# A change to a kernel

A Trainium2 kernel in raw Bass. Each change is traced through the code before it is run; then its result is given, and at the end why.

## The inputs

From the reference program:

~~~python
kernel_name = 'mk_gnn_ffn_d2_gnn_r16_6b0e25'
~~~

The reference program's inputs, by name, type and shape:

~~~text
x: float32 [1250, 768]
src: int32 [40000]
dst: int32 [40000]
L0_gnn_W1s: float32 [768, 768]
L0_gnn_b1s: float32 [768]
L0_gnn_W1d: float32 [768, 768]
L0_gnn_b1d: float32 [768]
L0_gnn_attn1: float32 [8, 96]
L0_gnn_ln1_w: float32 [768]
L0_gnn_ln1_b: float32 [768]
L0_gnn_Wos: float32 [768, 768]
L0_gnn_bos: float32 [768]
L0_gnn_Wod: float32 [768, 768]
L0_gnn_bod: float32 [768]
L0_gnn_attno: float32 [1, 768]
L0_gnn_lno_w: float32 [768]
L0_gnn_lno_b: float32 [768]
L0_ffn_phi: float32 [768, 32, 32]
L0_ffn_scale: float32 [1]
L0_ffn_w1: float32 [32, 768, 192]
L0_ffn_b1: float32 [32, 192]
L0_ffn_w2: float32 [32, 192, 768]
L0_ffn_b2: float32 [32, 768]
L1_gnn_W1: float32 [768, 768]
L1_gnn_b1: float32 [768]
L1_gnn_W2: float32 [768, 768]
L1_gnn_b2: float32 [768]
L1_ffn_router_w: float32 [768, 8]
L1_ffn_router_b: float32 [8]
L1_ffn_w1: float32 [8, 768, 1152]
L1_ffn_b1: float32 [8, 1152]
L1_ffn_w2: float32 [8, 1152, 768]
L1_ffn_b2: float32 [8, 768]
~~~

## The kernel

This version passes the check below. Parts that the changes do not touch are left out, as marked.

~~~python
from contextlib import ExitStack
import concourse.bass as bass
from concourse import mybir
ALU = mybir.AluOpType
ACT = mybir.ActivationFunctionType
AX = mybir.AxisListType
# ... lines 7 to 12 stand in the diff
ROWS = NB * P
LAST = NODES - (NB - 1) * P
KD = D // P
EDGES = 40000
UN = 4
GROUPS = -(-EDGES // (P * UN))
TILES = GROUPS * UN
VISITS = GROUPS + NB - 1
QT = TILES // 4
HALF = D // 2
NEG = -1.0e30
NO_NODE = 4096
HEADS = 8
BANK = 512
ds = bass.ds
def bcast(ap, axis, n):
    new = ap.unsqueeze(axis)
    shape = list(new.shape)
    shape[axis] = n
    return new.broadcast_to(shape)
class Chain:
    def __init__(self, eng, sem):
        self.eng, self.sem, self.base, self.i, self.per, self.n = eng, sem, 0, None, 0, 0
    def loop(self, i, per):
        self.base += self.n
        self.i, self.per, self.n = i, per, 0
    def end(self, times):
        assert self.n == self.per, (self.n, self.per)
        self.base += self.per * times
        self.i, self.n = None, 0
# ... lines 43 to 45 left out
        at = self.base + self.n
# ... lines 47 to 57 left out
    def sb(self, name, shape, dt=F32):
        return self.enter_context(self.nc.sbuf_tensor(f"{self.name}_{name}", shape, dt))
    def ps(self, name, shape):
        return self.enter_context(self.nc.psum_tensor(f"{self.name}_{name}", shape, F32))
    def sem(self, name):
        self.sems.append(self.nc.alloc_semaphore(f"{self.name}_{name}"))
        return self.sems[-1]
def blk(t, b):
    return t[:, ds(b, 1), :].squeeze(1)
# ... lines 67 to 69 left out
    chain.eng.nop(nofuse=True)
    chain(nc.vector.bn_aggr(mv, st[:]))
def layer_norms(nc, dve, chain, H, X, W, weight=None, bias=None):
# ... lines 73 to 90 left out
        self.val, self.root, self.rstd, self.sq = (c.sb(x, [P, NB]) for x in ("val", "root", "rstd", "sq"))
        self.s_val, self.s_root, self.n, self.m = c.sem("val"), c.sem("root"), 0, 0
def inverse_roots(nc, dve, chain, W, val, root, out):
    W.n += 1
    dve.sem_inc(W.s_val, 1)
    dve.wait_ge(W.s_root, W.n)
    chain(nc.vector.reciprocal(out[:], root[:]))
    chain(nc.vector.tensor_tensor(W.sq[:], out[:], out[:], ALU.mult))
    chain(nc.vector.tensor_tensor(W.sq[:], W.sq[:], val[:], ALU.mult))
    chain(nc.vector.tensor_scalar(W.sq[:], W.sq[:], -0.5, 1.5, ALU.mult, ALU.add))
    chain(nc.vector.tensor_tensor(out[:], out[:], W.sq[:], ALU.mult))
def square_roots(nc, act, W, val, root):
    W.m += 1
    act.wait_ge(W.s_val, W.m)
    nc.scalar.activation(root[:], val[:], ACT.Sqrt).then_inc(W.s_root, 1)
def setup(nc, R, x, src, dst):
    with Scope(nc, "set") as c:
        rows = c.sb("rows", [QT, 2, 4, P], I32)
        rowsf = c.sb("rowsf", [QT, 2, 4, P])
        first = c.sb("first", [1, GROUPS], I32)
        firstf = c.sb("firstf", [1, GROUPS])
        steps = c.sb("steps", [1, VISITS])
        before = c.sb("before", [1, VISITS, GROUPS - 1])
        svf = c.sb("svf", [1, VISITS])
        cvf = c.sb("cvf", [1, VISITS])
        ones = c.sb("ones", [P, P])
        turned = c.ps("turned", [P, 2, 4, P])
        s_zero, s_x, s_e, s_f = c.sem("zero"), c.sem("x"), c.sem("edges"), c.sem("first")
        s_gi, s_id, s_iota, s_cast, s_t, s_v = (c.sem(n) for n in ("gi", "ident", "iota", "cast", "turned", "v"))
        full = EDGES - 3 * QT * P
        block = c.enter_context(nc.Block())
        @block.sync
        def _(sp):
            sp.wait_ge(s_zero, 3)
            sp.dma_start(R.X[:, 0:NB - 1, :], x[0:(NB - 1) * P, :].rearrange("(b p) d -> p b d", p=P)).then_inc(s_x, 16)
            sp.dma_start(R.X[0:LAST, NB - 1, :], x[(NB - 1) * P:NODES, :]).then_inc(s_x, 16)
            for j, e in enumerate((src, dst)):
                whole = full // P
                sp.dma_start(rows[:, j, 0:3, :], e[0:3 * QT * P].rearrange("(q t p) -> t q p", q=3, p=P)).then_inc(s_e, 16)
                sp.dma_start(rows[0:whole, j, 3, :], e[3 * QT * P:3 * QT * P + whole * P].rearrange("(t p) -> t p", p=P)).then_inc(s_e, 16)
                sp.dma_start(rows[whole:whole + 1, j, 3, 0:full - whole * P], e[3 * QT * P + whole * P:EDGES].rearrange("(t p) -> t p", t=1)).then_inc(s_e, 16)
            with nc.allow_non_contiguous_dma("one destination of each group"):
# ... lines 133 to 143 stand in the diff
        @block.vector
        def _(dve):
            chain = Chain(dve, s_v)
            nc.vector.memset(R.X[:, NB - 1, :], 0.0).then_inc(s_zero, 1)
            nc.vector.memset(rows[:, 0], 0).then_inc(s_zero, 1)
            nc.vector.memset(rows[:, 1], NO_NODE).then_inc(s_zero, 1)
            dve.wait_ge(s_f, 32)
# ... lines 151 to 159 left out
            dve.wait_ge(s_e, 96)
            nc.vector.tensor_copy(rowsf[:], rows[:]).then_inc(s_cast, 1)
# ... lines 162 to 170 left out
        def _(pe):
            pe.wait_ge(s_id, 1)
            pe.wait_ge(s_cast, 1)
            for j in range(2):
                for q in range(4):
                    last = nc.tensor.transpose(turned[:, j, q, 0:QT], rowsf[:, j, q, :], R.ident[0:QT, 0:QT])
            last.then_inc(s_t, 1)
def norm_rows(nc, R, name, l2=False):
    with Scope(nc, name) as c:
        W = Roots(c)
        sq = c.sb("squares", [P, D])
        s_v = c.sem("v")
        block = c.enter_context(nc.Block())
        @block.scalar
        def _(act):
            for _ in range(2 if l2 else 1):
                square_roots(nc, act, W, W.val, W.root)
        @block.vector
        def _(dve):
            chain = Chain(dve, s_v)
            layer_norms(nc, dve, chain, R.H, R.X, W)
            if l2:
                with dve.Fori(0, NB) as b:
                    chain.loop(b, 1)
                    h = blk(R.H, b)
                    chain(nc.vector.scalar_tensor_tensor(out=sq[:], in0=h, scalar=1.0, in1=h, op0=ALU.mult, op1=ALU.mult, accum_out=W.val[:, ds(b, 1)]))
                chain.end(NB)
                chain(nc.vector.tensor_scalar(W.val[:], W.val[:], 1e-24, None, ALU.max))
# ... lines 199 to 205 stand in the diff
    width = heads * he
    half = width // 2
    loads = n * (KD + 1) + 1 if gat else n * KD
# ... lines 209 to 224 stand in the diff
        def _(sp):
            for j in range(n):
                for k in range(KD):
                    sp.dma_start(w[j][:, k, :, 0:hd], weights[j][k * P:(k + 1) * P, :].rearrange("p (h e) -> p h e", h=heads)).then_inc(s_w, 16)
                if gat:
                    sp.dma_start(bias[j][:, :, 0:hd], biases[j].rearrange("(o h e) -> o h e", o=1, h=heads)).then_inc(s_w, 16)
            if gat:
# ... lines 232 to 244 stand in the diff
            dve.sem_inc(s_turn, 2)
# ... lines 246 to 251 stand in the diff
                        a = w[j][:, k] if k < KD else bias[j][:]
# ... lines 253 to 269 stand in the diff
            for s in range(2):
                act.sem_inc(s_store[s], 16)
# ... lines 272 to 367 stand in the diff
        S = c.sb("S", [QT, 4, heads, W])
        pen = c.sb("pen", [QT, 2, 4, heads, W])
        run = c.sb("run", [QT, 2, heads, W])
# ... lines 371 to 378 left out
        s_v, s_turn, s_copied, s_side, s_rows, s_carry, s_back = (c.sem(x) for x in ("v", "turn", "copied", "side", "rows", "carry", "back"))
        s_exp, s_exped, s_ret, s_retd = c.sem("exp"), c.sem("exped"), c.sem("ret"), c.sem("retd")
        block = c.enter_context(nc.Block())
# ... lines 382 to 424 left out
        def _(dve):
# ... lines 426 to 454 left out
            dve.sem_inc(s_side, 1)
            dve.wait_ge(s_rows, 1)
            chain(nc.vector.tensor_copy(rowsd[:], psR[:, :, 0:TILES]))
            last, first, dfirst, dlast = (rowsd[:, j, :] for j in range(4))
            whole, cont, nocont = a[:, 0, :], a[:, 1, :], a[:, 2, :]
            T1 = TILES - 1
# ... lines 461 to 468 stand in the diff
            chain(nc.vector.tensor_scalar(a[:, 3:5, :], a[:, 3:5, :], -NEG, NEG, ALU.mult, ALU.add))
            nc.vector.tensor_tensor_scan(seen[:, 0, :], a[:, 3, :], last, NEG, ALU.add, ALU.max)
            chain(nc.vector.tensor_tensor_scan(seen[:, 1, ::-1], a[:, 4, ::-1], first[:, ::-1], NEG, ALU.add, ALU.max))
# ... lines 472 to 475 left out
            dve.sem_inc(s_carry, 1)
# ... lines 477 to 481 left out
            for q in it:
# ... lines 483 to 485 left out
                dve.sem_inc(s_exp, 1)
def aggregate(nc, R, name, table, width, heads=0, count=False):
    cols = width + bool(count)
    cuts = [(0, 392), (392, cols)] if cols > 768 else [(0, HALF), (HALF, cols)]
    he = width // heads if heads else width
    with Scope(nc, name) as c:
        lists = c.sb("list", [P, 2, UN], I32)
        g = c.sb("g", [P, 2, UN, cols])
        sel = c.sb("sel", [P, 2, UN, P])
        psO = [c.ps(f"psO{s}", [P, 2, BANK]) for s in range(2)]
        s_v, s_list, s_zero = c.sem("v"), c.sem("list"), c.sem("zero")
        s_g = [[c.sem(f"g{s}{k}") for k in range(UN)] for s in range(2)]
        s_w = [[c.sem(f"w{s}{k}") for k in range(UN)] for s in range(2)]
        s_mm = [[c.sem(f"mm{s}{k}") for k in range(UN)] for s in range(2)]
        s_sel, s_add = c.sem("sel"), c.sem("add")
        block = c.enter_context(nc.Block())
# ... lines 502 to 575 left out
def finish_gat(nc, R, name, heads, weight, bias, first):
    hd = D // heads
    he = hd + 2
    with Scope(nc, name) as c:
        W = Roots(c)
        wt, bs = c.sb("weight", [P, D]), c.sb("bias", [P, D])
        den = c.sb("den", [P, 2, heads, 1])
        v, e = c.sb("values", [P, 2, D]), c.sb("e", [P, 2, D])
        s_w, s_v, s_low, s_exp = c.sem("weights"), c.sem("v"), c.sem("low"), c.sem("exp")
        block = c.enter_context(nc.Block())
        @block.sync
        def _(sp):
            sp.dma_start(wt[:], weight.partition_broadcast(P)).then_inc(s_w, 16)
            sp.dma_start(bs[:], bias.partition_broadcast(P)).then_inc(s_w, 16)
        @block.scalar
        def _(act):
            with act.Fori(0, NB // 2) as i:
                for s in range(2):
                    act.wait_ge(s_low, i * 2 + s + 1)
                    nc.scalar.activation(e[:, s, :], e[:, s, :], ACT.Exp).then_inc(s_exp, 1)
            if first:
                square_roots(nc, act, W, W.val, W.root)
            square_roots(nc, act, W, W.val, W.root)
        @block.vector
        def _(dve):
            chain = Chain(dve, s_v)
            def low(i, s):
                acc = blk(R.acc, i * 2 + s)[:, 0:heads * he].rearrange("p (h e) -> p h e", h=heads)
                chain(nc.vector.tensor_scalar(den[:, s], acc[:, :, hd:hd + 1], 1e-30, None, ALU.max))
                chain(nc.vector.reciprocal(den[:, s], den[:, s]))
                chain(nc.vector.tensor_tensor(v[:, s, :].rearrange("p (h e) -> p h e", h=heads), acc[:, :, 0:hd], den[:, s].broadcast_to([P, heads, hd]), ALU.mult))
                nc.vector.tensor_scalar(e[:, s, :], v[:, s, :], 0.0, None, ALU.min).then_inc(s_low, 1)
            def high(i, s):
# ... lines 609 to 612 left out
                if first:
                    chain(nc.vector.scalar_tensor_tensor(out=y, in0=v[:, s, :], scalar=-1.0, in1=blk(R.H, b), op0=ALU.add, op1=ALU.add))
                else:
# ... lines 616 to 622 stand in the diff
                low(i, 1)
                high(i, 0)
                low(i + 1, 0)
                high(i, 1)
            chain.end(NB // 2 - 1)
            low(NB // 2 - 1, 1)
# ... lines 629 to 635 stand in the diff
                with dve.Fori(0, NB) as b:
                    nc.vector.tensor_tensor(blk(R.X, b), blk(R.X, b), blk(R.H, b), ALU.add)
EXPERTS, SLOTS, HID = 32, 32, 192
SE = EXPERTS * SLOTS
KS = SE // P
HC = HID // 2
def soft_logits(nc, R, name, phi, scale, disp, comb, ph):
    with Scope(nc, name) as c:
        sq = c.sb("sq", [P, 2, SE])
        f = c.sb("f", [P, 2, SE])
        ones, sc = c.sb("ones", [P, P]), c.sb("scale", [P, 1])
        rows = [c.sb(f"rows{s}", [P, D]) for s in range(2)]
        rowsT = [c.sb(f"rowsT{s}", [P, KD, P]) for s in range(2)]
        gm, rm, gs, rs = c.sb("gm", [P, 2, EXPERTS, 1]), c.sb("rm", [P, 2]), c.sb("gs", [P, 2, EXPERTS, 1]), c.sb("rs", [P, 2])
        psT = [c.ps(f"psT{s}", [P, 2, BANK]) for s in range(2)]
        psO = [c.ps(f"psO{s}", [P, 2, BANK]) for s in range(2)]
        s_w, s_v, s_sq, s_n, s_clip, s_root, s_phi = (c.sem(x) for x in ("weights", "v", "sq", "n", "clip", "root", "phi"))
        s_rows, s_turn, s_turned, s_mm, s_exp, s_sub = (c.sem(x) for x in ("rows", "turn", "turned", "mm", "exp", "sub"))
        block = c.enter_context(nc.Block())
        @block.sync
        def _(sp):
            sp.dma_start(ph[:], phi.rearrange("(k p) e s -> p k (e s)", p=P)).then_inc(s_w, 16)
            sp.dma_start(sc[:], scale.partition_broadcast(P)).then_inc(s_w, 16)
# ... lines 659 to 683 left out
            def turn(i, s):
                b = i * 2 + s
                dve.wait_ge(s_turn, b + 1)
                nc.vector.tensor_copy(rows[s][:], blk(R.H, b)).then_inc(s_rows, 1)
                dve.wait_ge(s_turn, b + 3)
                dve.wait_ge(s_mm, b + 1)
                nc.vector.tensor_copy(rowsT[s][:].rearrange("p (a k) q -> p a (k q)", a=2), psT[s][:, :, 0:HALF]).then_inc(s_turned, 1)
# ... lines 691 to 750 left out
        ps = [c.ps(f"ps{j}", [P, BANK]) for j in range(4)]
        s_mm, s_copy = c.sem("mm"), c.sem("copy")
        block = c.enter_context(nc.Block())
        @block.tensor
        def _(pe):
            for n in range(2 * KD):
                k, a = n // 2, n % 2
                if n >= 4:
                    pe.wait_ge(s_copy, n - 3)
                for b in range(NB):
                    m = P if b < NB - 1 else LAST
                    last = nc.tensor.matmul(ps[n % 4][:], R.H[0:m, b, k * P:(k + 1) * P], disp[0:m, b, a * BANK:(a + 1) * BANK], start=(b == 0), stop=(b == NB - 1))
                last.then_inc(s_mm, 1)
        @block.scalar
        def _(act):
            for n in range(2 * KD):
                act.wait_ge(s_mm, n + 1)
                nc.scalar.copy(slotsT[:, n // 2, n % 2 * BANK:(n % 2 + 1) * BANK], ps[n % 4][:]).then_inc(s_copy, 1)
def soft_experts(nc, R, name, w1, b1, w2, b2, slotsT, eo):
    with Scope(nc, name) as c:
# ... lines 771 to 778 left out
        s_b, s_bt, s_bc, s_h, s_gelu, s_e, s_out = (c.sem(x) for x in ("b", "bt", "bc", "h", "gelu", "e", "out"))
        s_w1, s_w2, s_free = ([c.sem(f"{x}{s}") for s in range(2)] for x in ("w1", "w2", "free"))
        G = EXPERTS // 4
        block = c.enter_context(nc.Block())
# ... lines 783 to 808 left out
        def _(dve):
            for s in range(2):
                dve.sem_inc(s_free[s], 1)
            dve.sem_inc(s_e, 1)
            dve.sem_inc(s_out, 2)
            dve.wait_ge(s_b, 80)
            with dve.Fori(0, G // 2) as i:
                for s in range(2):
                    g = i * 2 + s
                    dve.wait_ge(s_e, g + 2)
                    nc.vector.tensor_tensor(blk(eo, g).rearrange("p (a d) -> p a d", a=2), psE[s][:, :, 0:HALF],
                                            blk(b2t, g).rearrange("p (a d) -> p a d", a=2), ALU.add).then_inc(s_out, 1)
        @block.tensor
        def _(pe):
# ... lines 823 to 826 left out
            with pe.Fori(0, G // 2) as i:
                for t in range(2):
                    g = i * 2 + t
# ... lines 830 to 837 stand in the diff
                                                        slotsT[:, k, ds(g * P + j * SLOTS, SLOTS)], start=(k == 0), stop=(k == KD - 1))
                        last.then_inc(s_h, 1)
                    def outer(j):
# ... lines 841 to 844 left out
                        pe.wait_ge(s_gelu, g * 4 + j + 1)
# ... lines 846 to 849 left out
                        if j % 2:
                            last.then_inc(s_free[j // 2], 1)
# ... lines 852 to 861 left out
def soft_combine(nc, R, name, comb, eo):
    with Scope(nc, name) as c:
        rows = [c.sb(f"rows{s}", [P, SE]) for s in range(2)]
        rowsT = [c.sb(f"rowsT{s}", [P, KS, P]) for s in range(2)]
        psT = [c.ps(f"psT{s}", [P, 2, BANK]) for s in range(2)]
        psO = [c.ps(f"psO{s}", [P, 2, BANK]) for s in range(2)]
        s_rows, s_turn, s_turned, s_mm, s_add = (c.sem(x) for x in ("rows", "turn", "turned", "mm", "add"))
        block = c.enter_context(nc.Block())
# ... lines 870 to 882 left out
        def _(dve):
            dve.sem_inc(s_add, 2)
            with dve.Fori(0, NB // 2) as i:
                for s in range(2):
                    b = i * 2 + s
                    dve.wait_ge(s_mm, b + 3)
                    x = blk(R.X, b).rearrange("p (a d) -> p a d", a=2)
                    nc.vector.tensor_tensor(x, x, psO[s][:, :, 0:HALF], ALU.add).then_inc(s_add, 1)
# ... lines 891 to 907 left out
        bs = c.sb("bias", [P, D])
        s_w, s_v = c.sem("weights"), c.sem("v")
        block = c.enter_context(nc.Block())
        @block.sync
        def _(sp):
            sp.dma_start(bs[:], bias.partition_broadcast(P)).then_inc(s_w, 16)
# ... lines 914 to 926 left out
ME, MHID, TOP = 8, 1152, 2
# ... lines 928 to 933 left out
        w, bias, one = c.sb("w", [P, KD, ME]), c.sb("bias", [1, ME]), c.sb("one", [1, P])
        rows = [c.sb(f"rows{s}", [P, D]) for s in range(2)]
        rowsT = [c.sb(f"rowsT{s}", [P, KD, P]) for s in range(2)]
        pr, best = c.sb("probs", [P, NB, ME]), c.sb("best", [P, NB, ME])
        which, whichf = c.sb("which", [P, NB, ME], U32), c.sb("whichf", [P, NB, TOP])
        red = c.sb("red", [P, NB, 1])
        eight, rown, valid = c.sb("eight", [P, ME]), c.sb("rown", [P, NB]), c.sb("valid", [P, NB])
        spare, tri, ones = c.sb("spare", [P, NB, TOP]), c.sb("tri", [P, P]), c.sb("ones", [P, P])
# ... lines 942 to 949 left out
        psT = [c.ps(f"psT{s}", [P, 2, BANK]) for s in range(2)]
        psL = [c.ps(f"psL{s}", [P, BANK]) for s in range(2)]
        psC = c.ps("psC", [P, 2, NB, ME])
        s_w, s_v, s_c, s_rows, s_turn, s_turned, s_mm = (c.sem(x) for x in ("weights", "v", "consts", "rows", "turn", "turned", "mm"))
        s_logit, s_sub, s_exp, s_member, s_rank, s_slot, s_st, s_init, s_sc, s_ld = (
            c.sem(x) for x in ("logit", "sub", "exp", "member", "rank", "slot", "st", "init", "sc", "ld"))
        block = c.enter_context(nc.Block())
# ... lines 957 to 986 left out
        def _(act):
            act.wait_ge(s_sub, 1)
            nc.scalar.activation(pr[:], pr[:], ACT.Exp).then_inc(s_exp, 1)
# ... lines 990 to 1083 left out
        rows = [R.H[:, s, :] for s in range(2)]
        y = [R.H[:, 2 + s, :] for s in range(2)]
        b2t = [R.H[:, 4 + s, :] for s in range(2)]
        rowsT = c.sb("rowsT", [P, KD, P])
        hT = [c.sb(f"hT{s}", [P, KH, P]) for s in range(2)]
        psT = c.ps("psT", [P, 2, BANK])
        psH = [c.ps(f"psH{j}", [P, BANK]) for j in range(4)]
        psY = c.ps("psY", [P, 2, BANK])
        s_b, s_bt, s_bc, s_turn, s_turned, s_h, s_gelu, s_y, s_add = (c.sem(x) for x in ("b", "bt", "bc", "turn", "turned", "h", "gelu", "y", "add"))
        s_w1, s_w2, s_b2, s_rows, s_st = ([c.sem(f"{x}{s}") for s in range(2)] for x in ("w1", "w2", "b2", "rows", "st"))
        block = c.enter_context(nc.Block())
# ... lines 1095 to 1204 left out
def combine(nc, R, name, out_table, out):
    with Scope(nc, name) as c:
        g = [[R.H[:, 2 * s + k, :] for k in range(TOP)] for s in range(4)]
        s_v, s_done, s_st = c.sem("v"), c.sem("done"), c.sem("st")
        s_g = [c.sem(f"g{s}") for s in range(4)]
        block = c.enter_context(nc.Block())
        @block.gpsimd
        def _(pool):
            for b in range(NB):
                if b >= 4:
                    pool.wait_ge(s_done, b - 3)
                m = P if b < NB - 1 else LAST
                for k in range(TOP):
                    nc.gpsimd.indirect_dma_start(out=g[b % 4][k][0:m], out_offset=None, in_=out_table,
                                                 in_offset=bass.IndirectOffsetOnAxis(ap=R.slot[0:m, b, k:k + 1], axis=0)).then_inc(s_g[b % 4], 16)
        @block.vector
        def _(dve):
            chain = Chain(dve, s_v)
            for b in range(NB):
                dve.wait_ge(s_g[b % 4], 32 * (b // 4 + 1))
                m = P if b < NB - 1 else LAST
                x = R.X[0:m, b, :]
                chain(nc.vector.scalar_tensor_tensor(out=x, in0=g[b % 4][0][0:m], scalar=R.gate[0:m, b, 0:1], in1=x, op0=ALU.mult, op1=ALU.add))
                nc.vector.scalar_tensor_tensor(out=x, in0=g[b % 4][1][0:m], scalar=R.gate[0:m, b, 1:2], in1=x, op0=ALU.mult, op1=ALU.add).then_inc(s_done, 1)
        @block.sync
        def _(sp):
            for b in range(NB):
                m = P if b < NB - 1 else LAST
                sp.wait_ge(s_done, b + 1)
                sp.dma_start(out[b * P:b * P + m, :], R.X[0:m, b, :]).then_inc(s_st, 16)
            sp.wait_ge(s_st, 16 * NB)
def program(nc, A, out):
    with ExitStack() as ctx:
        def sb(name, shape, dt=F32):
            return ctx.enter_context(nc.sbuf_tensor(name, shape, dt))
        class R:
            pass
        R.ident = sb("ident", [P, P])
        R.nodes = sb("nodes", [P, ROWS])
        R.X = sb("X", [P, NB, D])
        R.H = sb("H", [P, NB, D])
        R.src = sb("src", [P, TILES], I32)
        R.dsti = sb("dsti", [P, TILES], I32)
        R.dst = sb("dst", [P, TILES])
        R.ends = sb("ends", [QT, 1, 4, P + 2])
# ... lines 1250 to 1280 stand in the diff
        with ExitStack() as soft:
            comb = soft.enter_context(nc.sbuf_tensor("comb", [P, NB, SE], F32))
            slotsT = soft.enter_context(nc.sbuf_tensor("slotsT", [P, KD, SE], F32))
            with nc.sbuf_tensor("disp", [P, NB, SE], F32) as disp:
                soft_logits(nc, R, "m1", A["L0_ffn_phi"], A["L0_ffn_scale"], disp, comb, slotsT)
                soft_slots(nc, R, "m2", disp, slotsT)
            eo = R.H
            soft_experts(nc, R, "m3", A["L0_ffn_w1"], A["L0_ffn_b1"], A["L0_ffn_w2"], A["L0_ffn_b2"], slotsT, eo)
            soft_combine(nc, R, "m4", comb, eo)
        if DEBUG: dump(nc, R.X, "d_x2")
# ... lines 1291 to 1300 stand in the diff
        if DEBUG: dump(nc, R.X, "d_x3")
        norm_rows(nc, R, "ln3")
        R.gate, R.slot = sb("gate", [P, NB, TOP]), sb("slot", [P, NB, TOP], I32)
        R.slot_node, R.block_expert = sb("slot_node", [P, MB], I32), sb("block_expert", [1, MB], I32)
        R.list = sb("list", [P, 2], I32)
# ... lines 1306 to 1310 left out
DEBUG = 0
def dump(nc, t, name):
    with Scope(nc, name) as c:
        o = nc.dram_tensor(name, t.shape, F32, kind="Internal").ap()
        s = c.sem("s")
        block = c.enter_context(nc.Block())
        @block.sync
        def _(sp):
            sp.dma_start(o, t[:]).then_inc(s, 16)
            sp.wait_ge(s, 16)
# ... lines 1321 to 1339 left out
~~~

## The check

Each version is built for the chip and then run in the instruction-level simulator with its race detector on. The run must end, and the outputs must be finite and agree with the reference within bounds. A version can fail by a data race, a semaphore race, a deadlock, NaN or inf, wrong values, a read of memory that it has not written, or a refusal by the build. The simulator fills memory that was never written with NaN and refuses most reads of bytes that still belong to an earlier tile.

## Change 1, to the kernel above

~~~diff
--- before.py
+++ after.py
@@ -7,6 +7,7 @@
 F32 = mybir.dt.float32
 I32 = mybir.dt.int32
 U32 = mybir.dt.uint32
+FR = mybir.dt.float32r
 P = 128
 NODES, D = 1250, 768
 NB = -(-NODES // P)
@@ -133,11 +134,16 @@
                 sp.dma_start(first[:, 0:GROUPS - 1], dst[0:(GROUPS - 1) * P * UN].rearrange("(g e) -> g e", e=P * UN)[:, 0:1].rearrange("g o -> o g")).then_inc(s_f, 16)
                 sp.dma_start(first[:, GROUPS - 1:GROUPS], dst[(GROUPS - 1) * P * UN:(GROUPS - 1) * P * UN + 1].rearrange("(a b) -> a b", a=1)).then_inc(s_f, 16)
             sp.wait_ge(s_x, 32)
+            sp.wait_ge(s_e, 96)
+            for q in range(4):
+                sp.dma_start(R.dst_rows.rearrange("g (u p) -> (g u) p", p=P)[q * QT:(q + 1) * QT, :], rows[:, 1, q, :]).then_inc(s_f, 16)
+            sp.wait_ge(s_f, 96)
         @block.gpsimd
         def _(pool):
             nc.gpsimd.memset(ones[:], 1.0).then_inc(s_gi, 1)
             nc.gpsimd.iota(R.nodes[:], [[1, ROWS]], 0, 0, allow_small_or_imprecise_dtypes=True).then_inc(s_iota, 1)
             nc.gpsimd.iota(steps[:], [[1, VISITS]], 0, 0, allow_small_or_imprecise_dtypes=True).then_inc(s_iota, 1)
+            nc.gpsimd.iota(R.row_node[:], [[P, NB]], 0, 1, allow_small_or_imprecise_dtypes=True)
             pool.wait_ge(s_gi, 1)
             nc.gpsimd.affine_select(out=R.ident[:], in_=ones[:], compare_op=ALU.is_equal, fill=0.0, base=0,
                                     pattern=[[-1, P]], channel_multiplier=1).then_inc(s_id, 1)
@@ -199,7 +205,7 @@
                 inverse_roots(nc, dve, chain, W, W.val, W.root, W.rstd)
                 with dve.Fori(0, NB) as b:
                     nc.vector.tensor_scalar(blk(R.H, b), blk(R.H, b), W.rstd[:, ds(b, 1)], None, ALU.mult)
-def project(nc, R, name, weights, tables, biases=None, attn=None, heads=1):
+def project(nc, R, name, weights, table, biases=None, attn=None, heads=1):
     n, gat = len(weights), attn is not None
     hd = D // heads
     he = hd + 2 if gat else hd
@@ -209,16 +215,15 @@
     with Scope(nc, name) as c:
         w = [c.sb(f"w{j}", [P, KD, heads, he]) for j in range(n)]
         bias = [c.sb(f"bias{j}", [1, heads, he]) for j in range(n)] if gat else []
-        at = c.sb("attn", [P, D]) if gat else None
-        prod = c.sb("prod", [P, D]) if gat else None
         ones = c.sb("ones", [1, P])
         rows = [c.sb(f"rows{s}", [P, D]) for s in range(2)]
+        prod, at = rows
         rowsT = [c.sb(f"rowsT{s}", [P, KD, P]) for s in range(2)]
-        out = [[c.sb(f"out{j}{s}", [P, width]) for s in range(2)] for j in range(n)] if gat else []
+        out = [c.sb(f"out{s}", [P, width]) for s in range(2)] if gat else []
         psT = [c.ps(f"psT{s}", [P, 2, BANK]) for s in range(2)]
         psO = [c.ps(f"psO{j}", [P, 2, BANK]) for j in range(n)]
         s_w, s_v, s_wide, s_rows = c.sem("weights"), c.sem("v"), c.sem("wide"), c.sem("rows")
-        s_turn, s_turned, s_mm, s_taken = c.sem("turn"), c.sem("turned"), c.sem("mm"), c.sem("taken")
+        s_turn, s_turned, s_mm, s_taken, s_low = (c.sem(x) for x in ("turn", "turned", "mm", "taken", "low"))
         s_store = [c.sem(f"store{s}") for s in range(2)]
         block = c.enter_context(nc.Block())
         @block.sync
@@ -232,13 +237,11 @@
                 sp.dma_start(at[:], attn.partition_broadcast(P)).then_inc(s_w, 16)
             with sp.Fori(0, NB // 2) as i:
                 for s in range(2):
-                    for j in range(n):
-                        b = i * 2 + s
-                        sp.wait_ge(s_taken, b * n + n + j + 1)
-                        rowsof = out[j][s][:] if gat else R.own[:, ds(b, 1), :].squeeze(1)
-                        sp.dma_start(tables[j][ds(b * P, P), :], rowsof).then_inc(s_store[s], 16)
+                    b = i * 2 + s
+                    sp.wait_ge(s_taken, b * n + n + 1)
+                    sp.dma_start(table[ds(b * P, P), :], out[s][:] if gat else blk(R.own, b)).then_inc(s_store[s], 16)
             for s in range(2):
-                sp.wait_ge(s_store[s], 16 * (1 + n * NB // 2))
+                sp.wait_ge(s_store[s], 16 * (1 + NB // 2))
         @block.vector
         def _(dve):
             chain = Chain(dve, s_v)
@@ -246,6 +249,9 @@
             dve.sem_inc(s_mm, 2)
             nc.vector.memset(ones[:], 1.0).then_inc(s_wide, 1)
             if gat:
+                odd = R.udl.shape[2] - heads
+                nc.vector.memset(R.ud[:, :, heads:heads + odd].bitcast(F32), 1.0)
+                nc.vector.memset(R.udl[:, :, heads:heads + odd].bitcast(F32), 0.0)
                 dve.wait_ge(s_w, 16 * loads)
                 for j in range(n):
                     for k in range(KD + 1):
@@ -253,17 +259,38 @@
                         m = P if k < KD else 1
                         pr = prod[0:m, :].rearrange("p (h e) -> p h e", h=heads)
                         nc.vector.memset(a[:, :, hd:hd + 1], 0.0 if k < KD or j else 1.0)
-                        chain(nc.vector.tensor_tensor(pr, a[:, :, 0:hd], at[0:m, :].rearrange("p (h e) -> p h e", h=heads), ALU.mult))
+                        chain(nc.vector.scalar_tensor_tensor(out=pr, in0=a[:, :, 0:hd], scalar=0.2, in1=at[0:m, :].rearrange("p (h e) -> p h e", h=heads),
+                                                             op0=ALU.mult, op1=ALU.mult))
                         chain(nc.vector.tensor_reduce(a[:, :, hd + 1:hd + 2], pr, AX.X, ALU.add))
                 dve.sem_inc(s_wide, 1)
-            with dve.Fori(0, NB // 2) as i:
-                for s in range(2):
-                    b = i * 2 + s
-                    dve.wait_ge(s_turn, b + 1)
-                    nc.vector.tensor_copy(rows[s][:], R.H[:, ds(b, 1), :].squeeze(1)).then_inc(s_rows, 1)
-                    dve.wait_ge(s_turn, b + 3)
-                    dve.wait_ge(s_mm, b + 1)
-                    nc.vector.tensor_copy(rowsT[s][:].rearrange("p (a k) q -> p a (k q)", a=2), psT[s][:, :, 0:HALF]).then_inc(s_turned, 1)
+            def turn(i, s):
+                b = i * 2 + s
+                dve.wait_ge(s_turn, b + 1)
+                nc.vector.tensor_copy(rows[s][:], blk(R.H, b)).then_inc(s_rows, 1)
+                dve.wait_ge(s_turn, b + 3)
+                dve.wait_ge(s_mm, b + 1)
+                nc.vector.tensor_copy(rowsT[s][:].rearrange("p (a k) q -> p a (k q)", a=2), psT[s][:, :, 0:HALF]).then_inc(s_turned, 1)
+            def low(b):
+                dve.wait_ge(s_taken, b * n + n + 2)
+                hi = blk(R.fd, b).bitcast(F32).rearrange("p (a e) -> p a e", a=2)
+                nc.vector.tensor_tensor(blk(R.fdl, b).rearrange("p (a e) -> p a e", a=2), psO[1][:, :, 0:half], hi, ALU.subtract).then_inc(s_low, 1)
+                dve.wait_ge(s_low, b * 3 + 2)
+                for t, r in enumerate((R.fd, R.fdl)):
+                    nc.vector.tensor_copy(blk((R.ud, R.udl)[t], b)[:, 0:heads],
+                                          blk(r, b).bitcast(F32).rearrange("p (h e) -> p h e", h=heads)[:, :, hd + 1:hd + 2].squeeze(2)).then_inc(s_low, 1)
+            dve.sem_inc(s_low, 1)
+            turn(0, 0)
+            with dve.Fori(0, NB // 2 - 1) as i:
+                turn(i, 1)
+                if gat:
+                    low(i * 2)
+                turn(i + 1, 0)
+                if gat:
+                    low(i * 2 + 1)
+            turn(NB // 2 - 1, 1)
+            if gat:
+                low(NB - 2)
+                low(NB - 1)
         @block.scalar
         def _(act):
             act.sem_inc(s_taken, n)
@@ -272,96 +299,176 @@
             with act.Fori(0, NB // 2) as i:
                 for s in range(2):
                     b = i * 2 + s
-                    act.wait_ge(s_store[s], i * 16 * n + 16)
+                    act.wait_ge(s_store[s], i * 16 + 16)
                     act.wait_ge(s_mm, b + 3)
-                    for j in range(n):
-                        src = psO[j][:, :, 0:half]
-                        if gat:
-                            nc.scalar.copy(out[j][s][:].rearrange("p (a e) -> p a e", a=2), src).then_inc(s_taken, 1)
-                        else:
-                            nc.scalar.activation(R.own[:, ds(b, 1), :].squeeze(1).rearrange("p (a e) -> p a e", a=2), src, ACT.Copy,
-                                                 scale=R.dinv[:, ds(b, 1)]).then_inc(s_taken, 1)
+                    if gat:
+                        nc.scalar.copy(out[s][:].rearrange("p (a e) -> p a e", a=2), psO[0][:, :, 0:half]).then_inc(s_taken, 1)
+                        nc.scalar.copy(blk(R.fd, b).rearrange("p (a e) -> p a e", a=2), psO[1][:, :, 0:half]).then_inc(s_taken, 1)
+                    else:
+                        nc.scalar.activation(blk(R.own, b).rearrange("p (a e) -> p a e", a=2), psO[0][:, :, 0:half], ACT.Copy,
+                                             scale=R.dinv[:, ds(b, 1)]).then_inc(s_taken, 1)
         @block.tensor
         def _(pe):
             pe.wait_ge(s_wide, 2 if gat else 1)
             pe.wait_ge(s_w, 16 * loads)
-            with pe.Fori(0, NB // 2) as i:
-                for s in range(2):
-                    b = i * 2 + s
-                    pe.wait_ge(s_rows, b + 1)
-                    for k in range(KD):
-                        last = nc.tensor.transpose(psT[s][:, k // 3, (k % 3) * P:(k % 3 + 1) * P], rows[s][:, k * P:(k + 1) * P], R.ident[:])
-                    last.then_inc(s_turn, 1)
-                    pe.wait_ge(s_taken, b * n + n)
-                    pe.wait_ge(s_turned, b + 1)
-                    for j in range(n):
-                        for a in range(2):
-                            o = psO[j][:, a, 0:half]
-                            cut = slice(a * half, (a + 1) * half)
-                            for k in range(KD):
-                                last = nc.tensor.matmul(o, rowsT[s][:, k, :], w[j][:, k].rearrange("p h e -> p (h e)")[:, cut],
-                                                        start=(k == 0), stop=(not gat and k == KD - 1))
-                            if gat:
-                                last = nc.tensor.matmul(o, ones[:], bias[j][:].rearrange("p h e -> p (h e)")[:, cut], start=False, stop=True)
-                    last.then_inc(s_mm, 1)
-def logits(nc, R, name, fs, fd, attn, heads):
+            def turn(b, s):
+                pe.wait_ge(s_rows, b + 1)
+                for k in range(KD):
+                    last = nc.tensor.transpose(psT[s][:, k // 3, (k % 3) * P:(k % 3 + 1) * P], rows[s][:, k * P:(k + 1) * P], R.ident[:])
+                last.then_inc(s_turn, 1)
+            def multiply(b, s):
+                pe.wait_ge(s_taken, b * n + n)
+                if gat:
+                    pe.wait_ge(s_low, b * 3 + 1)
+                pe.wait_ge(s_turned, b + 1)
+                for j in range(n):
+                    for a in range(2):
+                        o = psO[j][:, a, 0:half]
+                        cut = slice(a * half, (a + 1) * half)
+                        for k in range(KD):
+                            last = nc.tensor.matmul(o, rowsT[s][:, k, :], w[j][:, k].rearrange("p h e -> p (h e)")[:, cut],
+                                                    start=(k == 0), stop=(not gat and k == KD - 1))
+                        if gat:
+                            last = nc.tensor.matmul(o, ones[:], bias[j][:].rearrange("p h e -> p (h e)")[:, cut], start=False, stop=True)
+                last.then_inc(s_mm, 1)
+            turn(0, 0)
+            with pe.Fori(0, NB // 2 - 1) as i:
+                turn(i * 2 + 1, 1)
+                multiply(i * 2, 0)
+                turn(i * 2 + 2, 0)
+                multiply(i * 2 + 1, 1)
+            turn(NB - 1, 1)
+            multiply(NB - 2, 0)
+            multiply(NB - 1, 1)
+def logits(nc, R, name, fs, attn, heads):
     hd = D // heads
     he = hd + 2
     width = heads * he
+    half = width // 2 + width // 2 % 2
+    cuts = [(0, half), (half, width)]
+    SU = R.ud.shape[2]
+    if heads == 1:
+        added = [(0, half)]
+        parts = [(0, half), (half, D)]
+    else:
+        added = [(0, half), (half, half + 2 * he)]
+        parts = [(h * he, h * he + hd) for h in range(heads)]
+    by_pe = added[-1][1]
     with Scope(nc, name) as c:
-        at = c.sb("attn", [P, D])
-        lists = [c.sb(f"list{j}", [P, UN], I32) for j in range(2)]
-        g = [c.sb(f"g{j}", [P, UN, width]) for j in range(2)]
-        z = c.sb("z", [P, UN, width])
-        zr = c.sb("zr", [P, 2, D])
-        part = c.sb("part", [P, 2, heads, UN])
-        s_at, s_v = c.sem("attn"), c.sem("v")
-        s_list, s_unlist = c.sem("list"), c.sem("unlist")
-        s_g = [c.sem(f"g{k}") for k in range(UN)]
-        s_free = [c.sem(f"free{k}") for k in range(UN)]
-        s_sum, s_part, s_done = c.sem("sum"), c.sem("part"), c.sem("done")
+        at = c.sb("attn", [P, width])
+        lists = c.sb("list", [P, 2, UN], I32)
+        g = c.sb("g", [P, 2, UN, width])
+        dsts = c.sb("dsts", [P, 2, UN * P], I32)
+        spread = c.sb("spread", [P, 2, UN, P], FR)
+        z = c.sb("z", [P, 2, width - by_pe])
+        zr = c.sb("zr", [P, 2, width])
+        part = c.sb("part", [P, 2, UN, len(parts)])
+        psZ = [c.ps(f"psZ{j}", [P, 2, BANK]) for j in range(2)]
+        psU = [c.ps(f"psU{s}", [P, BANK]) for s in range(2)]
+        s_at, s_v, s_dve, s_list, s_z = c.sem("attn"), c.sem("v"), c.sem("dve"), c.sem("list"), c.sem("z")
+        s_g = [[c.sem(f"g{s}{k}") for k in range(UN)] for s in range(2)]
+        s_d = [c.sem(f"d{s}") for s in range(2)]
+        s_spread, s_mm, s_part, s_sum = c.sem("spread"), c.sem("mm"), c.sem("part"), c.sem("sum")
         block = c.enter_context(nc.Block())
         @block.sync
         def _(sp):
-            sp.dma_start(at[:], attn.partition_broadcast(P)).then_inc(s_at, 16)
+            sp.dma_start(at[:].rearrange("p (h e) -> p h e", h=heads)[:, :, 0:hd], attn.rearrange("(h e) -> h e", h=heads).partition_broadcast(P)).then_inc(s_at, 16)
+            with sp.Fori(0, VISITS // 2) as i:
+                for s in range(2):
+                    v = i * 2 + s
+                    grp = sp.value_load(R.visit_group[0:1, ds(v, 1)], min_val=0, max_val=GROUPS - 1)
+                    sp.wait_ge(s_spread, v + 1)
+                    sp.dma_start(dsts[:, s, :], R.dst_rows[ds(grp, 1), :].squeeze(0).partition_broadcast(P)).then_inc(s_d[s], 16)
         @block.gpsimd
         def _(pool):
-            with pool.Fori(0, GROUPS) as i:
-                for k in range(UN):
-                    pool.wait_ge(s_free[k], i + 1)
-                    for j, e in enumerate((R.src, R.dsti)):
-                        nc.gpsimd.tensor_copy(lists[j][:, k:k + 1], e[:, ds(i * UN + k, 1)]).then_inc(s_list, 1)
-                    pool.wait_ge(s_list, (i * UN + k) * 2 + 2)
-                    pool.nop(nofuse=True)
-                    for j, table in enumerate((fs, fd)):
+            with pool.Fori(0, VISITS // 2) as i:
+                for s in range(2):
+                    v = i * 2 + s
+                    grp = pool.value_load(R.visit_group[0:1, ds(v, 1)], min_val=0, max_val=GROUPS - 1)
+                    pool.wait_ge(s_part, (v - 0) * UN + UN)
+                    nc.gpsimd.tensor_copy(lists[:, s, :], R.src[:, ds(grp * UN, UN)]).then_inc(s_list, 1)
+                    for k in range(UN):
+                        pool.wait_ge(s_part, v * UN + k + 1)
+                        pool.wait_ge(s_list, v + 1)
+                        pool.nop(nofuse=True)
                         nc.gpsimd.indirect_dma_start(
-                            out=g[j][:, k, :], out_offset=None, in_=table,
-                            in_offset=bass.IndirectOffsetOnAxis(ap=lists[j][:, k:k + 1], axis=0)).then_inc(s_g[k], 16)
+                            out=g[:, s, k, :], out_offset=None, in_=fs,
+                            in_offset=bass.IndirectOffsetOnAxis(ap=lists[:, s, k:k + 1], axis=0)).then_inc(s_g[s][k], 16)
         @block.vector
         def _(dve):
             chain = Chain(dve, s_v)
-            for k in range(UN):
-                dve.sem_inc(s_free[k], 1)
+            chain(nc.vector.memset(R.L[:, 0:heads, :], 0.0))
             dve.wait_ge(s_at, 16)
-            chain(nc.vector.tensor_scalar(at[:], at[:], 0.8, None, ALU.mult))
-            with dve.Fori(0, GROUPS) as i:
-                chain.loop(i, 1)
+            ah = at[:].rearrange("p (h e) -> p h e", h=heads)[:, :, 0:hd]
+            chain(nc.vector.tensor_scalar(ah, ah, 0.8, None, ALU.mult))
+            dve.sem_inc(s_part, 2 * UN)
+            dve.sem_inc(s_spread, 2)
+            dve.sem_inc(s_sum, 2)
+            def make(i, s):
+                v = i * 2 + s
+                blk_ = dve.value_load(R.visit_block[0:1, ds(v, 1)], min_val=0, max_val=NB - 1)
+                dve.wait_ge(s_d[s], i * 16 + 16)
+                nc.vector.tensor_scalar(spread[:, s].rearrange("p k e -> p (k e)"), dsts[:, s, :], R.row_node[:, ds(blk_, 1)], None, ALU.is_equal).then_inc(s_spread, 1)
+            def visit(i, s):
+                v = i * 2 + s
+                grp = dve.value_load(R.visit_group[0:1, ds(v, 1)], min_val=0, max_val=GROUPS - 1)
                 for k in range(UN):
-                    dve.wait_ge(s_g[k], i * 32 + 32)
-                    nc.vector.tensor_tensor(z[:, k, :], g[0][:, k, :], g[1][:, k, :], ALU.add).then_inc(s_free[k], 1)
-                    dve.wait_ge(s_free[k], i + 2)
-                    for h in range(heads):
-                        last = nc.vector.scalar_tensor_tensor(
-                            out=zr[:, k % 2, h * hd:(h + 1) * hd], in0=z[:, k, h * he:h * he + hd], scalar=0.0,
-                            in1=at[:, h * hd:(h + 1) * hd], op0=ALU.max, op1=ALU.mult,
-                            accum_out=part[:, 0, h, k:k + 1])
-                    last.then_inc(s_part, 1)
-                    if k >= 1 or True:
-                        dve.wait_ge(s_part, i * UN + k + 1)
-                zlin = z[:].rearrange("p k (h e) -> p h k e", h=heads)[:, :, :, hd + 1:hd + 2].squeeze(3)
-                chain(nc.vector.tensor_scalar(part[:, 1], zlin, 0.2, None, ALU.mult))
-                nc.vector.tensor_tensor(R.L[:, 0:heads, ds(i * UN, UN)], part[:, 0], part[:, 1], ALU.add).then_inc(s_done, 1)
-                dve.wait_ge(s_done, i + 1)
+                    n, j = v * UN + k, k % 2
+                    dve.wait_ge(s_mm, n + 1)
+                    nc.vector.tensor_tensor(z[:, j, :], psZ[j][:, 1, by_pe - half:width - half], g[:, s, k, by_pe:width], ALU.add).then_inc(s_z, 1)
+                    ins = None
+                    for m, (lo, hi) in enumerate(parts):
+                        if lo >= by_pe and ins is not None and parts[m - 1][0] < by_pe:
+                            dve.wait_ge(s_z, n + 1)
+                        src = z[:, j, lo - by_pe:hi - by_pe] if lo >= by_pe else psZ[j][:, lo // half, lo % half:lo % half + hi - lo]
+                        ins = nc.vector.scalar_tensor_tensor(out=zr[:, j, lo:hi], in0=src, scalar=0.0, in1=at[:, lo:hi], op0=ALU.max, op1=ALU.mult,
+                                                             accum_out=part[:, s, k, m:m + 1])
+                    ins.then_inc(s_part, 1)
+                dve.wait_ge(s_part, v * UN + 3 * UN)
+                if heads == 1:
+                    chain(nc.vector.tensor_tensor(part[:, s, :, 0:1], part[:, s, :, 0:1], part[:, s, :, 1:2], ALU.add))
+                pt = part[:, s, :, 0:heads]
+                u = psU[s][:, 0:UN * SU].rearrange("p (k u) -> p k u", u=SU)
+                chain(nc.vector.tensor_tensor(pt, pt, u[:, :, 0:heads], ALU.add))
+                chain(nc.vector.tensor_tensor(pt, pt, u[:, :, heads:heads + 1].broadcast_to([P, UN, heads]), ALU.mult))
+                sums = R.L[:, 0:heads, ds(grp * UN, UN)]
+                nc.vector.tensor_tensor(sums, sums, pt.rearrange("p k h -> p h k"), ALU.add).then_inc(s_sum, 1)
+                dve.wait_ge(s_sum, v + 3)
+            per = 3 if heads == 1 else 2
+            make(0, 0)
+            with dve.Fori(0, VISITS // 2 - 1) as i:
+                chain.loop(i, 2 * per)
+                make(i, 1)
+                visit(i, 0)
+                make(i + 1, 0)
+                visit(i, 1)
+            chain.end(VISITS // 2 - 1)
+            make(VISITS // 2 - 1, 1)
+            visit(VISITS // 2 - 1, 0)
+            visit(VISITS // 2 - 1, 1)
+        @block.tensor
+        def _(pe):
+            with pe.Fori(0, VISITS // 2) as i:
+                for s in range(2):
+                    v = i * 2 + s
+                    b = pe.value_load(R.visit_block[0:1, ds(v, 1)], min_val=0, max_val=NB - 1)
+                    pe.wait_ge(s_sum, v + 1)
+                    pe.wait_ge(s_spread, v + 3)
+                    for k in range(UN):
+                        n, j = v * UN + k, k % 2
+                        pe.wait_ge(s_part, n + 2 * UN - 1)
+                        for a, (lo, hi) in enumerate(cuts):
+                            for t, r in enumerate((R.fd, R.fdl)):
+                                nc.tensor.matmul(psZ[j][:, a, 0:hi - lo], spread[:, s, k, :], r[:, ds(b, 1), lo:hi].squeeze(1), start=(t == 0), stop=False)
+                        u = psU[s][:, k * SU:(k + 1) * SU]
+                        for t, r in enumerate((R.ud, R.udl)):
+                            nc.tensor.matmul(u, spread[:, s, k, :], blk(r, b), start=(k == 0 and t == 0), stop=False, skip_group_check=True)
+                        pe.wait_ge(s_g[s][k], i * 16 + 16)
+                        lin = g[:, s, k, :].rearrange("p (h e) -> p h e", h=heads)[:, :, hd + 1:hd + 2].squeeze(2)
+                        nc.tensor.matmul(u[:, 0:heads], R.ident[:], lin, start=False, stop=(k == UN - 1), skip_group_check=True)
+                        for a, (lo, hi) in enumerate(added):
+                            last = nc.tensor.matmul(psZ[j][:, a, 0:hi - lo], R.ident[:], g[:, s, k, lo:hi], start=False, stop=True, skip_group_check=True)
+                        last.then_inc(s_mm, 1)
 def edge_softmax(nc, R, name, heads):
     W = P + 2
     with Scope(nc, name) as c:
@@ -461,8 +568,7 @@
             nc.vector.tensor_tensor(whole, dfirst, dlast, ALU.is_equal)
             nc.vector.tensor_tensor(cont[:, 0:T1], dfirst[:, 1:TILES], dlast[:, 0:T1], ALU.is_equal)
             chain(nc.vector.memset(cont[:, T1:TILES], 0.0))
-            for j, v in ((2, cont[:, 0:T1]), ):
-                chain(nc.vector.tensor_scalar(a[:, 2, 0:T1], v, -NEG, NEG, ALU.mult, ALU.add))
+            chain(nc.vector.tensor_scalar(nocont[:, 0:T1], cont[:, 0:T1], -NEG, NEG, ALU.mult, ALU.add))
             nc.vector.tensor_tensor(a[:, 3, 1:TILES], whole[:, 1:TILES], cont[:, 0:T1], ALU.mult)
             nc.vector.tensor_tensor(a[:, 4, 0:TILES], whole, cont, ALU.mult)
             chain(nc.vector.memset(a[:, 3, 0:1], 0.0))
@@ -616,7 +722,6 @@
                     chain(nc.vector.tensor_scalar(y, v[:, s, :], -1.0, None, ALU.add))
             if first:
                 chain(nc.vector.tensor_scalar(W.val[:], R.acc[:, :, heads * he:heads * he + 1].squeeze(2), 1.0, None, ALU.add))
-                R_dinv = R.dinv
             low(0, 0)
             with dve.Fori(0, NB // 2 - 1) as i:
                 chain.loop(i, 10)
@@ -629,7 +734,7 @@
             high(NB // 2 - 1, 0)
             high(NB // 2 - 1, 1)
             if first:
-                inverse_roots(nc, dve, chain, W, W.val, W.root, R_dinv)
+                inverse_roots(nc, dve, chain, W, W.val, W.root, R.dinv)
             dve.wait_ge(s_w, 32)
             layer_norms(nc, dve, chain, R.H, R.acc, W, wt[:], bs[:])
             if not first:
@@ -830,8 +935,6 @@
                     def hidden(j):
                         if j % 2 == 0:
                             pe.wait_ge(s_w1[j // 2], g * 32 + 32)
-                        if j < 2:
-                            pe.wait_ge(s_gelu, g * 4) if False else None
                         for m in range(2):
                             for k in range(KD):
                                 last = nc.tensor.matmul(psH[j % 2][:, m, :], w1t[j // 2][:, j % 2, k, m * HC:(m + 1) * HC],
@@ -1250,31 +1353,35 @@
         R.visit_group = sb("visit_group", [1, VISITS], I32)
         R.visit_block = sb("visit_block", [1, VISITS], I32)
         R.dinv = sb("dinv", [P, NB])
+        R.row_node = sb("row_node", [P, NB])
+        R.dst_rows = nc.dram_tensor("dst_rows", (GROUPS, UN * P), I32, kind="Internal").ap()
         def table(name, width, rows=ROWS):
             return nc.dram_tensor(name, (rows, width), F32, kind="Internal").ap()
         setup(nc, R, A["x"], A["src"], A["dst"])
         norm_rows(nc, R, "ln0")
-        fs, fd = table("fs1", D + 16), table("fd1", D + 16)
         with ExitStack() as gat:
             R.L = gat.enter_context(nc.sbuf_tensor("L", [P, HEADS, TILES], F32))
-            attn1 = A["L0_gnn_attn1"].rearrange("h d -> (h d)")
-            project(nc, R, "p1", [A["L0_gnn_W1s"], A["L0_gnn_W1d"]], [fs, fd], [A["L0_gnn_b1s"], A["L0_gnn_b1d"]], attn1, HEADS)
-            logits(nc, R, "l1", fs, fd, attn1, HEADS)
-            if DEBUG: dump(nc, R.L, "dL")
-            edge_softmax(nc, R, "s1", HEADS)
-            if DEBUG: dump(nc, R.L, "dE")
-            R.acc = gat.enter_context(nc.sbuf_tensor("acc", [P, NB, D + 17], F32))
-            aggregate(nc, R, "a1", fs, D + 16, HEADS, count=True)
-            if DEBUG: dump(nc, R.acc, "dA")
-            finish_gat(nc, R, "f1", HEADS, A["L0_gnn_ln1_w"], A["L0_gnn_ln1_b"], True)
-            if DEBUG: dump(nc, R.H, "d_h1")
-            attno = A["L0_gnn_attno"].rearrange("h d -> (h d)")
-            fs, fd = table("fs2", D + 2), table("fd2", D + 2)
-            project(nc, R, "p2", [A["L0_gnn_Wos"], A["L0_gnn_Wod"]], [fs, fd], [A["L0_gnn_bos"], A["L0_gnn_bod"]], attno, 1)
-            logits(nc, R, "l2", fs, fd, attno, 1)
-            edge_softmax(nc, R, "s2", 1)
-            aggregate(nc, R, "a2", fs, D + 2, 1)
-            finish_gat(nc, R, "f2", 1, A["L0_gnn_lno_w"], A["L0_gnn_lno_b"], False)
+            layers = ((1, HEADS, "W1s", "W1d", "b1s", "b1d", "attn1", "ln1_w", "ln1_b"),
+                      (2, 1, "Wos", "Wod", "bos", "bod", "attno", "lno_w", "lno_b"))
+            for n, heads, ws, wd, bs, bd, at, lw, lb in layers:
+                ws, wd, bs, bd, at, lw, lb = (A["L0_gnn_" + x] for x in (ws, wd, bs, bd, at, lw, lb))
+                at = at.rearrange("h d -> (h d)")
+                width = D + 2 * heads
+                fs = table(f"fs{n}", width)
+                with ExitStack() as dest:
+                    su = heads + 1 + (heads + 1) % 2
+                    R.fd, R.fdl = (dest.enter_context(nc.sbuf_tensor(f"fd{x}{n}", [P, NB, width], FR)) for x in "hl")
+                    R.ud, R.udl = (dest.enter_context(nc.sbuf_tensor(f"ud{x}{n}", [P, NB, su], FR)) for x in "hl")
+                    project(nc, R, f"p{n}", [ws, wd], fs, [bs, bd], at, heads)
+                    logits(nc, R, f"l{n}", fs, at, heads)
+                if DEBUG and n == 1: dump(nc, R.L, "dL")
+                edge_softmax(nc, R, f"s{n}", heads)
+                if DEBUG and n == 1: dump(nc, R.L, "dE")
+                with nc.sbuf_tensor(f"acc{n}", [P, NB, width + (n == 1)], F32) as R.acc:
+                    aggregate(nc, R, f"a{n}", fs, width, heads, count=(n == 1))
+                    if DEBUG and n == 1: dump(nc, R.acc, "dA")
+                    finish_gat(nc, R, f"f{n}", heads, lw, lb, n == 1)
+                if DEBUG and n == 1: dump(nc, R.H, "d_h1")
         if DEBUG: dump(nc, R.X, "d_x1")
         norm_rows(nc, R, "ln1", l2=True)
         if DEBUG: dump(nc, R.H, "d_xn")
@@ -1291,10 +1398,10 @@
         norm_rows(nc, R, "ln2")
         with ExitStack() as gcn:
             R.own = gcn.enter_context(nc.sbuf_tensor("own", [P, NB, D], F32))
-            R.acc = gcn.enter_context(nc.sbuf_tensor("acc2", [P, NB, D], F32))
+            R.acc = gcn.enter_context(nc.sbuf_tensor("gcn_acc", [P, NB, D], F32))
             for n, w, bias in ((1, "L1_gnn_W1", "L1_gnn_b1"), (2, "L1_gnn_W2", "L1_gnn_b2")):
                 hs = table(f"hs{n}", D)
-                project(nc, R, f"pc{n}", [A[w]], [hs])
+                project(nc, R, f"pc{n}", [A[w]], hs)
                 aggregate(nc, R, f"ac{n}", hs, D)
                 finish_gcn(nc, R, f"fc{n}", A[bias], n == 1)
                 if DEBUG and n==1: dump(nc, R.H, "d_c1")
~~~

### Trace

1. The hunks in order, without judgement.
- Constants: adds `FR` (float32r).
- `setup`, sync: adds a wait on `s_e` for 96, four stores of `rows[:, 1, q, :]` to DRAM `R.dst_rows` that increment `s_f`, and a wait on `s_f` for 96. Pool adds an iota into `R.row_node`.
- `project`: one table; `prod, at = rows`; `out` per slot; new `s_low`; the DVE and PE loops are software pipelined; `R.fd/fdl/ud/udl` are filled.
- `logits`: rewritten over 88 visits, with `psZ` (4 banks), `psU` (2 banks) and float32r selection matmuls.
- `edge_softmax`, `finish_gat`, `soft_experts`: renames and removal of dead code.
- `program`: `row_node`, `dst_rows`, a layer loop, scoped `fd`/`acc`; `gcn_acc` renamed.

2. `setup` shapes. EDGES 40000 gives GROUPS 79, TILES 316 and QT 79. `R.dst_rows` viewed as `(g u) p` is [316, 128], and q covers rows 79q to 79q+78, matching the load `"(q t p) -> t q p"`. The padding of `rows[:, 1]` is NO_NODE from the memset, ordered by `sp.wait_ge(s_zero, 3)`. The six edge loads total 96 on `s_e`, waited for in full. The bytes stored are therefore complete.

3. `s_f` in `setup`. Before the change only two DMAs raise it, the two loads into `first`, total 32. DVE has `dve.wait_ge(s_f, 32)`, which then meant both had landed. Now the same semaphore receives 4 × 16 more, and the sync wait for 96 agrees with 32 + 64. Question: can a new store count toward DVE's 32? Sync issues the two `first` loads, then waits `s_x` for 32 and `s_e` for 96, then issues the stores. Neither `s_x` nor `s_e` is raised by a `first` load, and no printed sync wait on `s_f` stands between.

4. Trying to close it by queue order. All these DMAs are on the sync queue, but the Trainium skill (DMA: Bandwidth & Descriptors) states that completion is not FIFO per issuing engine, and that with two in-flight DMAs on one semaphore a partial wait can be filled by the later one. The first load is 78 single elements and the second is one element, so each may use a different number of engines from a store of 79 partitions. Possible history: load B gives 16, store q=0 gives 16, `s_f` is 32, while load A has not finished `first[:, 0:78]`. DVE is then released.

5. Trying to close it by a DVE dependency. The stores would be safe if they were held until DVE passed the wait. DVE's only printed increments before it are the three on `s_zero`, which sync consumes at the very start; `s_cast` comes later and sync does not wait on it. The read of `first` is in lines 151 to 159, left out, but the wait itself is printed, and different increments can meet it. This stays open as a fault: the wait on `s_f` is ambiguous.

6. `row_node`: [P, NB], iota step 128 with channel multiplier 1, so partition p, block b holds 128b+p. It is read only in later blocks, after `setup`'s block has ended.

7. `project` counts. `s_taken` starts at n=2. `low(b)` waits 2b+4, both copies of block b; b=0 gives 4, b=9 gives 22. `s_low` starts at 1; the subtract makes 3b+2, as waited, and two copies make 3b+4, which is PE's `b * 3 + 1` for b+1. PE therefore cannot overwrite `psO[1]` before DVE has read it. The ACT read of `psO[1]` precedes the DVE read through `s_taken`, so those two do not collide.

8. `project` order. DVE runs turn 0, turn 1, low 0, turn 2, low 1; PE runs turn 0, turn 1, multiply 0, turn 2, multiply 1. `turn(2)` on DVE needs `s_mm` at 3, which multiply 0 gives. The tail is turn 9, low 8, low 9 against turn 9, multiply 8, multiply 9. No cycle. `at` is `rows[1]` and `prod` is `rows[0]`; their last readers are chained before `turn(0, 0)`. Stores: the final wait is 16 × 6 = 96, five stores plus the seed.

9. Space in `project`, layer 1, bytes per partition. Persistent: 512 + 5120 + 30720 + 30720 + 3792 + 2080 + 704 + 80 = 73728. L 10112 gives 83840. `fd`, `fdl` 62720 and `ud`, `udl` 800 give 147360. Weights 37632, bias 6272, ones 512, rows 6144, rowsT 6144, out 6272 give 210336. About 208 KiB is usable, so about 2,500 remain. PSUM is 4 + 4 banks.

10. `logits` slots. 88 visits. `s_part` starts at 8. PE at item n waits n+7, so items through n-2 are finished and `psZ[n % 2]` is free. Pool waits `v*4+k+1`, so item n-8, the same slot, is done. `s_sum` starts at 2 and PE waits v+1, so visit v-2 has released `psU[s]`. For v=0 the seed meets PE's wait on `s_sum`; for v=87, PE waits 88 on `s_sum`, seed 2 plus 86 visits.

11. `spread` and `dsts`. Sync waits `s_spread` v+1, so make v-2 has read `dsts[s]`. `make(v)` comes after `visit(v-2)`, whose last `s_mm` wait covers PE's reads of `spread[s]`. `s_d[s]` has one store in flight per slot. Chain count: two visits with 2 or 3 calls equals `2 * per`.

12. Values. `psU` gets `start` only at k=0, t=0, which clears the bank's bits once; later k's overwrite disjoint columns, as the Trainium skill (PSUM) permits. With heads 8, `by_pe` is 588 = 6 × 98, heads 6 and 7 take `z`; with heads 1, `by_pe` is 386 and part 1 reads `z[0:382]`. Unloaded columns of `at` are never read. The 0.2 moved into `project` and the 0.8 in `at` make the leaky slope. Operands are legal for their memories: Pool never touches PSUM, and each DVE instruction has one PSUM tensor.

13. Weighing. The pipelines in `project` and `logits` close by their counts. The earliest fault is in `setup`: `dve.wait_ge(s_f, 32)` now shares `s_f` with four unordered stores, so its 32 may be reached without both loads of `first`. A usual schedule may give right values, but the race detector looks at order. Forecast: a semaphore race on `s_f`. The remaining doubt is whether the detector takes DMAs of one queue as ordered.

Verdict before the run: it fails with a semaphore race (chance of passing: 23 in 100).

### Result

The version failed with a semaphore race.

~~~text
SemaphoreRace: DVE (I-84) waits for semaphore $103 set_first >= 32, which can be met by SP (I-61) (incremented it to 16), SP (I-62) (incremented it to 32) and also by SP (I-62) (incremented it to 32), SP (I-65) (incremented it to 48): on hardware the wait may pass after either.
~~~

## Why change 1 failed

Another version passed the same check. Against the failing version:

~~~diff
--- before.py
+++ after.py
@@ -116,7 +116,7 @@
         cvf = c.sb("cvf", [1, VISITS])
         ones = c.sb("ones", [P, P])
         turned = c.ps("turned", [P, 2, 4, P])
-        s_zero, s_x, s_e, s_f = c.sem("zero"), c.sem("x"), c.sem("edges"), c.sem("first")
+        s_zero, s_x, s_e, s_f, s_p = (c.sem(n) for n in ("zero", "x", "edges", "first", "padded"))
         s_gi, s_id, s_iota, s_cast, s_t, s_v = (c.sem(n) for n in ("gi", "ident", "iota", "cast", "turned", "v"))
         full = EDGES - 3 * QT * P
         block = c.enter_context(nc.Block())
@@ -136,8 +136,8 @@
             sp.wait_ge(s_x, 32)
             sp.wait_ge(s_e, 96)
             for q in range(4):
-                sp.dma_start(R.dst_rows.rearrange("g (u p) -> (g u) p", p=P)[q * QT:(q + 1) * QT, :], rows[:, 1, q, :]).then_inc(s_f, 16)
-            sp.wait_ge(s_f, 96)
+                sp.dma_start(R.dst_rows.rearrange("g (u p) -> (g u) p", p=P)[q * QT:(q + 1) * QT, :], rows[:, 1, q, :]).then_inc(s_p, 16)
+            sp.wait_ge(s_p, 64)
         @block.gpsimd
         def _(pool):
             nc.gpsimd.memset(ones[:], 1.0).then_inc(s_gi, 1)
@@ -459,13 +459,13 @@
                         pe.wait_ge(s_part, n + 2 * UN - 1)
                         for a, (lo, hi) in enumerate(cuts):
                             for t, r in enumerate((R.fd, R.fdl)):
-                                nc.tensor.matmul(psZ[j][:, a, 0:hi - lo], spread[:, s, k, :], r[:, ds(b, 1), lo:hi].squeeze(1), start=(t == 0), stop=False)
+                                nc.tensor.matmul(psZ[j][:, a, 0:hi - lo], spread[:, s, k, :], r[:, ds(b, 1), lo:hi].squeeze(1), start=(t == 0), stop=(t == 1))
                         u = psU[s][:, k * SU:(k + 1) * SU]
                         for t, r in enumerate((R.ud, R.udl)):
-                            nc.tensor.matmul(u, spread[:, s, k, :], blk(r, b), start=(k == 0 and t == 0), stop=False, skip_group_check=True)
+                            nc.tensor.matmul(u, spread[:, s, k, :], blk(r, b), start=(k == 0 and t == 0), stop=(t == 1), skip_group_check=True)
                         pe.wait_ge(s_g[s][k], i * 16 + 16)
                         lin = g[:, s, k, :].rearrange("p (h e) -> p h e", h=heads)[:, :, hd + 1:hd + 2].squeeze(2)
-                        nc.tensor.matmul(u[:, 0:heads], R.ident[:], lin, start=False, stop=(k == UN - 1), skip_group_check=True)
+                        nc.tensor.matmul(u[:, 0:heads], R.ident[:], lin, start=False, stop=True, skip_group_check=True)
                         for a, (lo, hi) in enumerate(added):
                             last = nc.tensor.matmul(psZ[j][:, a, 0:hi - lo], R.ident[:], g[:, s, k, lo:hi], start=False, stop=True, skip_group_check=True)
                         last.then_inc(s_mm, 1)
~~~

Semaphore `s_f` is raised by the two loads into `first`, 16 each, and DVE's `dve.wait_ge(s_f, 32)` meant that both had landed. The change gives the same semaphore to four stores into `R.dst_rows`, each `.then_inc(s_f, 16)`. Sync issues them after `sp.wait_ge(s_x, 32)` and `sp.wait_ge(s_e, 96)`, neither of which waits for a load of `first`.

So 32 can be made of one `first` load and one store. The message names these pairs: I-61 with I-62, or I-62 with I-65. Likely I-61 and I-62 are the two loads and I-65 the store for q = 0.

Deciding rule: the message says that different increments can meet the wait. The Trainium skill (DMA: Bandwidth & Descriptors) says that DMA completion is not FIFO per issuing engine, and that two in-flight DMAs on one semaphore can satisfy a wait early.

In the kernel before the change only the two loads raised `s_f`, so 32 was its full total.

The repair adds `s_p`, moves the stores to it and waits `sp.wait_ge(s_p, 64)`, 4 × 16. That cures the fault: `s_f` again counts only the loads. The diff also changes `stop` flags of matmuls in `logits`; these lines do not touch `s_f`, the message does not concern them, and nothing printed tells whether they were needed.

A chip could be harmed: the skill page reports stale reads from such sharing. DVE could use `first` before it has landed. Not run.

The trace in hindsight. The forecast was right. Steps 3 to 5 decided it: loads 32, stores 64, and no sync wait that ties the stores to the loads or to DVE's wait; the message confirms load plus store as a second way to reach 32. Step 11 has a false word: "`s_d[s]` has one store in flight" concerns loads from `R.dst_rows` into `dsts`, one per slot. The 210336 bytes in `project` and the 88 visits recount correctly. Step 4 does not work out its "may use a different number of engines", and the verdict does not need it. Step 12 does not weigh the `stop` flags that the passing version changes. Step 5 leaves the read of `first` to left-out lines. The doubt in step 13, whether one queue orders its DMAs for the detector, is settled for these increments: it does not order them. Within one ring it orders a later packet's write after an earlier packet's read.

To carry over. When a change adds DMAs to a semaphore that another engine already waits on at a partial total, check that nothing but the intended DMAs can make up that total before the wait passes; issue order on one queue does not ensure it.
